# A change to a kernel

A Trainium2 kernel in raw Bass. Each change is traced through the code before it is run; then its result is given, and at the end why.

## The inputs

From the reference program:

~~~python
kernel_name = 'mk_gnn_resnorm_d2_gnn_r32_9633d2'
~~~

The reference program's inputs, by name, type and shape:

~~~text
x: float32 [3125, 16]
src: int32 [100000]
dst: int32 [100000]
L0_gnn_W1: float32 [64, 32]
L0_gnn_b1: float32 [64]
L0_gnn_W2: float32 [16, 64]
L0_gnn_b2: float32 [16]
L1_gnn_W1: float32 [16, 32]
L1_gnn_b1: float32 [32]
L1_gnn_gamma: float32 [32]
L1_gnn_beta: float32 [32]
L1_gnn_W2: float32 [32, 16]
L1_gnn_b2: float32 [16]
~~~

## The kernel

This version passes the check below. Parts that the changes do not touch are left out, as marked.

~~~python
import concourse.bass as bass
from concourse import mybir
from contextlib import ExitStack
F32 = mybir.dt.float32
BF16 = mybir.dt.bfloat16
F16 = mybir.dt.float16
I32 = mybir.dt.int32
ALU = mybir.AluOpType
ACT = mybir.ActivationFunctionType
AX = mybir.AxisListType
SP = mybir.EngineType.SP
DVE = mybir.EngineType.DVE
P = 128
N_NODES = 3125
N_EDGES = 100000
D = 16
HID0 = 64
HID1 = 32
LO = 8
NB = -(-(N_NODES + 1) // LO)
NT = -(-NB // P)
TAIL = NB - (NT - 1) * P
PAD = N_NODES
QLO = 64
NQ = -(-(NB * LO) // QLO)
G = 4
NCH = -(-N_EDGES // (P * G)) * G
NG = NCH // G
RT = -(-NCH // P)
HG = 16
LN_EPS = 1e-5
WG = 32
WH = 16
NH = 2 * NG
LANES = 128
NHI = -(-NB * LO // LANES)
NKEY = NHI * WH
NA = NB * LO + WH
NBLK = 7
BLK = -(-NB * LO // NBLK)
WROW = 2 * HID0 + D
SPLIT = 3
PIECES = 8
KSRC = 6 * D
KDST = SPLIT * WG
YS = PIECES * D // 2
FROW = YS + D
NPAIR = NG // 2
SLOTS = 4
TURNS = NPAIR // SLOTS
GP = 2
FRING = 16
MAX_COUNT = 256
KR = (N_NODES - (NT - 1) * P * LO) // LO
def gnn(nc, x, src, dst, w0_in, b0_in, w0_out, b0_out, w1, b1, gamma, beta, w2, b2, consts, out):
    with ExitStack() as ctx:
        def sb(name, shape, dt=F32):
            return ctx.enter_context(nc.sbuf_tensor(name, shape, dt))
        def sem(name):
            return ctx.enter_context(nc.semaphore(name))
# ... lines 61 to 78 left out
        h_base = sb("h_base", [P, NH], I32)
# ... lines 80 to 82 left out
        zeros = sb("zeros", [P, P])
# ... lines 84 to 104 left out
        t_n = sb("t_n", [P, NT * LO, D])
        st = sb("st", [P, 4, NT * LO])
        al = sb("al", [P, NB])
        h_al = sb("h_al", [P, 2, NB])
        hc_al = sb("hc_al", [P, 2, NB])
        bn = sb("bn", [P, 8])
        stage = ExitStack()
        def esb(name, shape, dt=F32):
            return stage.enter_context(nc.sbuf_tensor(name, shape, dt))
        lo_stage = esb("lo_stage", [P, 16])
        oh_lo = esb("oh_lo", [P, 8, 2, LANES], BF16)
        oh_key = esb("oh_key", [P, 4, 2, NKEY], BF16)
        cnt_stage = esb("cnt_stage", [P, 4, NKEY], BF16)
        stage.close()
        y_hl = esb("y_hl", [P, NHI, D])
        r_hl = esb("r_hl", [P, NHI, D])
        y3 = esb("y3", [P, NHI, 3, D], BF16)
        agg3 = esb("agg3", [3 * D, NBLK * BLK])
        ctx.enter_context(stage.pop_all())
        room = ExitStack()
        stage = room
        node_i = esb("node_i", [P, 2, NCH], I32)
        a_f = esb("a_f", [P, 2, NCH])
        b_f = esb("b_f", [P, 2, NCH])
        dst_rel = esb("dst_rel", [P, NCH])
        f_win = esb("f_win", [P, 2 * SLOTS, WROW], BF16)
        stage = ExitStack()
# ... lines 132 to 159 left out
        prod = esb("prod", [P, G * 2, D])
# ... lines 161 to 164 left out
        dots = esb("dots", [P, G * 2])
        oh_a = esb("oh_a", [P, 2, G * 2, LO])
        m8 = esb("m8", [P, 2, G * 2, LO, D])
        RING = 4
        oh_b = esb("oh_b", [P, RING, NB])
        stage.close()
        f_rows = esb("f_rows", [P, SLOTS, 2 * G, FROW + D])
        f_stage = esb("f_stage", [P, SLOTS, 2 * G], I32)
        f_xT = esb("f_xT", [P, 2, G * P], BF16)
        f_ohT = esb("f_ohT", [P, 2 * SLOTS, G * P], BF16)
        f_dst = esb("f_dst", [P, 2 * SLOTS, G * P], BF16)
        f_hid = esb("f_hid", [P, 2, G * P])
        f_sq = esb("f_sq", [P, 2, 4 * G, D])
# ... lines 178 to 182 left out
        f_dots = esb("f_dots", [P, 4 * G])
        f_oha = esb("f_oha", [P, 2 * G, LO])
        f_m8 = esb("f_m8", [P, 2, 2 * G, LO, D])
        f_ohd = esb("f_ohd", [P, 2, 2 * G, WG])
        f_ohb = esb("f_ohb", [P, FRING, NB])
        acc_dst = esb("acc_dst", [D, NB * LO + WG])
        stage.close()
        room.close()
        counts = sb("counts", [P, NHI, NA], BF16)
        counts_f = counts[:, :, :].rearrange("p h n -> p (h n)").bitcast(F32)
        NZ = NHI * NA // 2
        ZP = NZ // 3
        hist_d = nc.dram_tensor("hist_d", (2, NQ * QLO), F32, kind="Internal").ap()
        table = [nc.dram_tensor(f"table{k}", (NB * LO, w), F32, kind="Internal").ap()
                 for k, w in enumerate((2 * D, D, D))]
        f_table = nc.dram_tensor("f_table", (NB * LO, FROW), F32, kind="Internal").ap()
        w_rows = nc.dram_tensor("w_rows", (SPLIT, NB * LO + WG, WROW), BF16, kind="Internal").ap()
        dst_d = nc.dram_tensor("dst_d", (NCH * P,), BF16, kind="Internal").ap()
        g_base_d = nc.dram_tensor("g_base_d", (NG,), I32, kind="Internal").ap()
        h_base_d = nc.dram_tensor("h_base_d", (NH,), I32, kind="Internal").ap()
        banks = [ctx.enter_context(nc.psum_tensor(f"bank{i}", [P, 512], F32)) for i in range(8)]
# ... lines 204 to 222 left out
        dve_fast = sem("dve_fast")
# ... lines 224 to 256 left out
        acc_ready = [sem(f"acc_ready{k}") for k in range(4)]
        al_ready = [sem(f"al_ready{k}") for k in range(5)]
        nl_ready = [sem(f"nl_ready{k}") for k in range(4)]
        root_in = [sem(f"root_in{k}") for k in range(3)]
        root_out = [sem(f"root_out{k}") for k in range(3)]
# ... lines 262 to 304 left out
        zeroed = sem("zeroed")
# ... lines 306 to 308 left out
        c_ps = sem("c_ps")
        dst_added = sem("dst_added")
        c_sb = sem("c_sb")
        c_added = sem("c_added")
# ... lines 313 to 317 left out
        PROJ_OUT = 16 * (2 * SPLIT + 1)
# ... lines 319 to 321 left out
            def load(dst_ap, src_ap, which=None):
                which = which or loaded
                n_loads[which] = n_loads.get(which, 0) + 16
                nc.sync.dma_start(dst_ap, src_ap).then_inc(which, 16)
# ... lines 326 to 391 left out
            def store_table(k, tile):
                sync.wait_ge(tab_ready[k], 1 if k else 2)
                nc.sync.dma_start(table[k][0:m, :].rearrange("(t b a) f -> b t (a f)", b=P, a=LO),
                                  tile[:, 0:NT - 1, :]).then_inc(tab_out[k], 16)
                nc.sync.dma_start(table[k][m:NB * LO, :].rearrange("(b a) f -> b (a f)", a=LO),
                                  tile[0:TAIL, NT - 1, :]).then_inc(tab_out[k], 16)
# ... lines 398 to 414 left out
                def windows(i, slots):
                    n = 2 * len(slots)
                    _, bases = nc.values_load_multi_w_load_instructions(
                        g_base[0:1, bass.ds(i * (2 * SLOTS) + GP, n)], engines=(SP,), min_val=0, max_val=NB * LO - 1)
                    for q in range(n):
                        sync.wait_ge(f_front, i * (2 * SLOTS) + q + 1)
                        sync.nop(nofuse=True)
                        nc.sync.dma_start(f_win[0:KDST, q, :], w_rows[:, bass.ds(bases[q], WG), :]).then_inc(f_in[q], 16)
                        nc.sync.dma_start(f_dst[0:KDST, q, :],
                                          dst_d[bass.ds(i * (2 * SLOTS * G * P) + q * G * P, G * P)].unsqueeze(0)
                                          .to_broadcast([KDST, G * P])).then_inc(f_in[q], 16)
# ... lines 426 to 446 left out
        def _(pool):
# ... lines 448 to 452 left out
            for t in range(NT):
                w = min(P, NB - t * P)
                k = slice(t * LO, (t + 1) * LO)
                nc.gpsimd.tensor_tensor(w_proj_f[0:w, k, :], w_proj_f[0:w, k, :], part_t[0:w, 0, k, :], ALU.subtract).then_inc(pool_step, 1)
                pool.wait_ge(pool_step, 3 * t + 1)
                nc.gpsimd.tensor_copy(part_t[0:w, 1, k, :], w_proj_f[0:w, k, :]).then_inc(pool_step, 1)
                pool.wait_ge(pool_step, 3 * t + 2)
                nc.gpsimd.tensor_tensor(part_t[0:w, 2, k, :], w_proj_f[0:w, k, :], part_t[0:w, 1, k, :], ALU.subtract).then_inc(pool_step, 1)
            pool.wait_ge(pool_step, 3 * NT)
            nc.gpsimd.memset(no_rows[:, :], 0.0).then_inc(parts_ready, 1)
            pool.wait_ge(parts, 1)
            pool.wait_ge(f_tab_out, 32)
# ... lines 465 to 467 left out
            with pool.If(fast > 0):
                for _ in range(SLOTS):
                    pool.sem_inc(f_free, 1)
                def gather(i, m):
                    j = i * SLOTS + m
                    pool.wait_ge(f_free, j + 1)
                    nc.gpsimd.tensor_copy(f_stage[:, m, :], node_i[:, 0, bass.ds(j * (2 * G), 2 * G)]).then_inc(f_staged, 1)
                    pool.wait_ge(f_staged, j + 1)
                    pool.nop(nofuse=True)
                    for c in range(2 * G):
                        nc.gpsimd.indirect_dma_start(
                            out=f_rows[:, m, c, 0:FROW], out_offset=None, in_=f_table,
                            in_offset=bass.IndirectOffsetOnAxis(ap=f_stage[:, m, c:c + 1], axis=0)
                        ).then_inc(f_gath[m], 16)
                with pool.Fori(0, TURNS) as i:
                    for m in range(SLOTS):
                        gather(i, m)
                for m in range(NPAIR - TURNS * SLOTS):
                    gather(TURNS, m)
                pool.wait_ge(acc_ready[3], 1)
                pool.wait_ge(dst_added, 1)
                nc.gpsimd.memset(counts_f[:, 0:ZP], 0.0).then_inc(zeroed, 1)
                for _ in range(8):
                    pool.sem_inc(c_lo, 1)
                with pool.Fori(0, NH // 8) as i:
                    pool.wait_ge(c_lo, i * 8 + 8)
                    pool.nop(nofuse=True)
                    nc.gpsimd.tensor_copy(lo_stage[:, :], lo_f[:, bass.ds(i * 16, 16)]).then_inc(c_los, 1)
                    pool.wait_ge(c_los, i + 1)
                    pool.nop(nofuse=True)
                    for r in range(8):
                        pool.wait_ge(c_ps, i * 8 + r + 1)
                        pool.nop(nofuse=True)
                        nc.gpsimd.tensor_scalar(oh_lo[:, r, 0, :], iota_k[:, 0:LANES], lo_stage[:, 2 * r:2 * r + 1], None,
                                                ALU.is_equal).then_inc(c_lo, 1)
            with pool.Else():
                for u in range(2):
                    pool.sem_inc(g_free_dve, 1)
                with pool.Fori(0, NG // 2) as i:
                    for u in range(2):
                        pool.wait_ge(turned, 2 * i + u + 1)
                        nc.gpsimd.tensor_copy(idx_stage[:, u, :, :],
                                              node_i[:, :, bass.ds(i * (2 * G) + u * G, G)]).then_inc(staged, 1)
                        pool.wait_ge(staged, 2 * i + u + 1)
                        pool.nop(nofuse=True)
# ... lines 513 to 520 left out
                for k in range(2):
# ... lines 522 to 524 left out
                    with pool.Fori(0, NG // 2) as i:
                        for u in range(2):
                            pool.wait_ge(l_free[k], 2 * i + u + 1)
                            nc.gpsimd.tensor_copy(idx_stage[:, u, 0, :],
                                                  node_i[:, 0, bass.ds(i * (2 * G) + u * G, G)]).then_inc(l_staged[k], 1)
                            pool.wait_ge(l_staged[k], 2 * i + u + 1)
                            pool.nop(nofuse=True)
# ... lines 532 to 537 left out
        def _(act):
            def front(n, u):
                act.wait_ge(turned, 2 * n + u + 1)
                nc.scalar.activation(xT[:, u, :], p_tr[u][0:64, :], ACT.Copy).then_inc(x_ready, 1)
                act.wait_ge(pre_ready, 2 * n + u - 1)
                nc.scalar.activation(hidT[:, u, :], p_hid[u][:, :], ACT.Relu,
                                     bias=bias_hid[:, 0:1]).then_inc(hid_ready, 1)
            act.wait_ge(xa_ps, 1)
            nc.scalar.activation(xa[:, :], misc[:, 0:NB], ACT.Copy).then_inc(xa_sb, 1)
            for t in range(NT):
                w = min(P, NB - t * P)
                for h in range(2):
                    k = t * LO + 4 * h
                    act.wait_ge(proj_ps, 2 * t + h + 1)
                    ps = p_tr[h][0:w, :].rearrange("p (a n) -> p a n", a=4)
                    nc.scalar.activation(w_table[0:w, 0, k:k + 4, 0:2 * HID0], ps, ACT.Copy)
                    nc.scalar.activation(w_proj_f[0:w, k:k + 4, :], ps, ACT.Copy).then_inc(win_w, 1)
            act.wait_ge(deg_ready, 1)
            nc.scalar.activation(dinv[:, :, :], dinv[:, :, :], ACT.Sqrt).then_inc(deg_root, 1)
            act.wait_ge(loaded, n_loads[loaded])
            act.wait_ge(flag_ready, 1)
            act.wait_ge(proj_out, PROJ_OUT)
            act.wait_ge(f_tab_out, 32)
            act.wait_ge(tab_out[0], 32)
            fast = act.value_load(flag[0:1, 0:1], min_val=0, max_val=1)
            def rows_out(i, m):
                j = i * SLOTS + m
                for gg in range(2):
                    act.wait_ge(f_turned, j * 2 + gg + 1)
                    turned_b = p_tr[gg][:, 0:G * P // 2].bitcast(BF16)
                    nc.scalar.activation(f_xT[0:KSRC, gg, :], turned_b[0:KSRC, :], ACT.Copy)
                    nc.scalar.activation(f_ohT[KSRC:P, 2 * (m % SLOTS) + gg, :], turned_b[KSRC:P, :], ACT.Copy).then_inc(f_xready, 1)
            def fast_front(i, m, ahead=True):
                j, w = i * SLOTS + m, m % 2
                for gg in range(2):
                    act.wait_ge(f_pre, j * 2 + gg + 1)
                    nc.scalar.activation(f_hid[:, gg, :], p_hid[gg][:, :], ACT.Relu,
                                         bias=bias_hid[:, 0:1]).then_inc(f_relu, 1)
                if ahead:
                    rows_out(i, m + 1)
                act.wait_ge(f_ref, j + 1)
                nc.scalar.activation(f_rows[:, m, :, FROW:FROW + D],
                                     p_ref[w][:, 4 * G * D:6 * G * D].rearrange("p (c f) -> p c f", f=D), ACT.Copy).then_inc(f_sqr, 1)
                act.wait_ge(f_sqd, j + 1)
                nc.scalar.activation(f_sq[:, w, :, :], p_ref[w][:, 0:4 * G * D].rearrange("p (c f) -> p c f", f=D),
                                     ACT.Square).then_inc(f_sqr, 1)
            with act.If(fast > 0):
                rows_out(0, 0)
                with act.Fori(0, TURNS) as i:
                    for m in range(SLOTS):
                        fast_front(i, m)
                for m in range(NPAIR - TURNS * SLOTS):
                    fast_front(TURNS, m, TURNS * SLOTS + m + 1 < NPAIR)
                def counts_out(i):
                    for r in range(8):
                        act.wait_ge(c_ps, i * 8 + r + 9)
                        act.nop(nofuse=True)
                        act.wait_ge(c_added, i * 8 + r + 1)
                        nc.scalar.activation(cnt_stage[:, r % 4, :], banks[r][:, 0:NKEY], ACT.Copy).then_inc(c_sb, 1)
                with act.Fori(0, NH // 8) as i:
                    counts_out(i)
            with act.Else():
                with act.Fori(0, NG // 2) as i:
                    front(i + 1, 0)
                    front(i + 1, 1)
            def root(k):
                act.wait_ge(root_in[k], 1)
                nc.scalar.activation(st[:, 2, :], st[:, 2, :], ACT.Sqrt).then_inc(root_out[k], 1)
            def product(k):
                with act.If(fast > 0):
                    for blk in range(1, NBLK, 2):
                        act.wait_ge(sp_ps[k], blk + 1)
                        nc.scalar.activation(agg3[:, blk * BLK:(blk + 1) * BLK], banks[blk][0:3 * D, 0:BLK],
                                             ACT.Copy).then_inc(sp_act[k], 1)
            root(0)
            product(0)
            act.wait_ge(root_in[1], 1)
            nc.scalar.activation(bn[:, 3:4], bn[:, 3:4], ACT.Sqrt).then_inc(root_out[1], 1)
            act.wait_ge(bn_ready, 1)
            for h in range(2):
                nc.scalar.activation(h_al[:, h, :], hc_al[:, h, :], ACT.Relu, scale=bn[:, 5:6],
# ... lines 619 to 622 left out
        def _(vec):
            counted = {dve: 0, dve_fast: 0, dve_general: 0}
            def step(ins, at=None, on=dve):
                counted[on] += 1
                ins.then_inc(on, 1)
                vec.wait_ge(on, counted[on] if at is None else at[0] * at[1] + counted[on])
            def tick(ins, on):
                counted[on] += 1
                ins.then_inc(on, 1)
            def settle(on, at=None):
                vec.wait_ge(on, counted[on] if at is None else at[0] * at[1] + counted[on])
            V = nc.vector
            def cover(tiles):
                for tile, value in tiles:
                    ins = V.memset(tile[tuple(slice(None) for _ in tile.shape)], value)
                return ins
# ... lines 639 to 671 left out
            def part_of_node(mask, shift, to):
                if shift is None:
                    step(V.tensor_scalar(part_i[:, :, :], node_i[:, :, :], mask, None, ALU.bitwise_and))
                else:
                    step(V.tensor_scalar(part_i[:, :, :], node_i[:, :, :], shift, None, ALU.logical_shift_right))
                step(V.tensor_copy(to[:, :, :], part_i[:, :, :]))
# ... lines 678 to 759 left out
            def bcast(t):
                return t.unsqueeze(2).to_broadcast([P, G * 2, D])
# ... lines 762 to 796 left out
            def one_hots(n, r0, sides, chunk, ready, used):
                for c in range(G):
                    for s in sides:
                        r = r0 % RING
                        vec.wait_ge(used, n + r0)
                        V.tensor_scalar(oh_b[:, r, :], iota_b, b_f[:, s, bass.ds(chunk + c, 1)], None,
                                        ALU.is_equal).then_inc(ready, 1)
                        r0 += 1
                return r0
            def fb(t):
                return t.unsqueeze(2).to_broadcast([P, 4 * G, D])
            def dst_one_hots(i, m, gg):
                q, turn = 2 * (m % SLOTS) + gg, i + m // SLOTS
                vec.wait_ge(f_in[q], turn * 32 + 32)
                V.tensor_scalar(f_ohT[0:KDST, q, :], f_dst[0:KDST, q, :], lane32[0:KDST, :], None, ALU.is_equal).then_inc(f_ohdt, 1)
            def add_window(j, w, gg, base):
                vec.wait_ge(f_wadd, j * 2 + gg + 1)
                k = 2 * (1 - w) + gg
                V.tensor_tensor(acc_dst[:, bass.ds(base, WG)], acc_dst[:, bass.ds(base, WG)],
                                misc[0:D, k * WG:(k + 1) * WG], ALU.add).then_inc(f_wadd, 1)
            def src_one_hot(j, m, c):
                vec.wait_ge(f_ohu, j * (2 * G) + c + 1)
                V.tensor_scalar(f_ohb[:, (m * 2 * G + c) % FRING, :], iota_b, b_f[:, 0, bass.ds(j * (2 * G) + c, 1)], None,
                                ALU.is_equal).then_inc(f_oh, 1)
# ... lines 821 to 878 left out
            def add_bases(i, n):
                _, bases = nc.values_load_multi_w_load_instructions(
                    g_base[0:1, bass.ds(i * (2 * SLOTS), n)], engines=(DVE,), min_val=0, max_val=NB * LO - 1)
                return bases
            def half_one_hots(i, r):
                h = i * 8 + r
                vec.wait_ge(c_ps, h + 5)
                for c in range(2):
                    V.tensor_scalar(oh_key[:, r % 4, c, :], iota_h[:, :], key_f[:, bass.ds(h * 2 + c, 1)], None,
                                    ALU.is_equal)
                V.tensor_scalar(oh_lo[:, r % 8, 1, :], iota_h[:, 0:LANES], lo_f[:, bass.ds(h * 2 + 1, 1)], None,
                                ALU.is_equal).then_inc(c_key, 1)
            def half_add(i, r, base):
                h = i * 8 + r
                vec.wait_ge(c_sb, h + 9)
                vec.wait_ge(c_added, h + 4)
                V.tensor_tensor(counts[:, :, bass.ds(base, WH)], counts[:, :, bass.ds(base, WH)],
                                cnt_stage[:, r % 4, :].rearrange("p (h d) -> p h d", d=WH), ALU.add).then_inc(c_added, 1)
            def half_bases(i):
                _, bases = nc.values_load_multi_w_load_instructions(
                    h_base[0:1, bass.ds(i * 8, 8)], engines=(DVE,), min_val=0, max_val=NB * LO - 1)
                return bases
            def nodes_from(bank, on):
                w = (NT - 1) * LO
                V.tensor_copy(s_n[:, 0:w, :], bank[:, 0:w * D].rearrange("p (c f) -> p c f", f=D))
                step(V.tensor_copy(s_n[0:TAIL, w:w + LO, :],
                                   bank[0:TAIL, w * D:(w + LO) * D].rearrange("p (c f) -> p c f", f=D)), on=on)
            def to_nodes(k):
                vec.wait_ge(acc_ready[k], 1)
                V.tensor_copy(al[:, :], acc[:, 0:NB]).then_inc(al_ready[k], 1)
                vec.wait_ge(nl_ready[k], 1)
                nodes_from(misc, dve_general)
            FSP = 9
            SPG = 13
            with vec.If(fast > 0):
                step(V.memset(acc_dst[:, :], 0.0), on=dve_fast)
                for _ in range(2):
                    vec.sem_inc(f_done, 1)
                    vec.sem_inc(f_sqd, 1)
                vec.sem_inc(f_wadd, 1)
                for m in range(2):
                    for gg in range(2):
                        dst_one_hots(0, m, gg)
                before = counted[dve_fast]
                with vec.Fori(0, TURNS) as i:
                    bases = add_bases(i, 2 * SLOTS)
                    for m in range(SLOTS):
                        fast_pair(i, m, True, bases[2 * m:2 * m + 2], (i, SLOTS * FSP))
                assert counted[dve_fast] == before + SLOTS * FSP, counted[dve_fast] - before
                counted[dve_fast] = before + TURNS * SLOTS * FSP
# ... lines 929 to 933 left out
                for gg in range(2):
                    add_window(NPAIR, NPAIR % 2, gg, bases[2 * rest + gg])
                vec.wait_ge(acc_ready[3], 1)
                V.tensor_copy(al[:, :], acc[:, 0:NB]).then_inc(al_ready[0], 1)
                vec.wait_ge(nl_ready[0], 1)
                nodes_from(misc, dve_fast)
                vec.wait_ge(dst_nl, 1)
                w = (NT - 1) * LO
                V.tensor_tensor(s_n[:, 0:w, :], s_n[:, 0:w, :], p_ref[0][:, 0:w * D].rearrange("p (c f) -> p c f", f=D), ALU.add)
                V.tensor_tensor(s_n[0:TAIL, w:w + LO, :], s_n[0:TAIL, w:w + LO, :],
                                p_ref[0][0:TAIL, w * D:(w + LO) * D].rearrange("p (c f) -> p c f", f=D),
                                ALU.add).then_inc(dst_added, 1)
                vec.wait_ge(dst_added, 1)
                V.memset(counts_f[:, ZP:NZ], 0.0)
                vec.wait_ge(zeroed, 1)
                for _ in range(4):
                    vec.sem_inc(c_added, 1)
                half_one_hots(0, 0)
                half_one_hots(0, 1)
                with vec.Fori(0, NH // 8 - 1) as i:
                    bases = half_bases(i)
                    for r in range(8):
                        half_one_hots(i, r + 2)
                        half_add(i, r, bases[r])
                i = NH // 8 - 1
                bases = half_bases(i)
                for r in range(8):
                    if r < 6:
                        half_one_hots(i, r + 2)
                    half_add(i, r, bases[r])
                step(V.memset(y_hl[:, :, :], 0.0), on=dve_fast)
            with vec.Else():
                step(V.tensor_copy(bias_rep[:, :, :].rearrange("p (g s) f -> p g (s f)", s=2),
                                   bias_ref[:, :, :].rearrange("p s f -> p (s f)").unsqueeze(1).to_broadcast([P, 2 * G, 2 * D])), on=dve_general)
                before = counted[dve_general]
                with vec.Fori(0, NG // 2) as i:
                    for u in range(2):
# ... lines 971 to 976 left out
            def nbc(t):
                return t.unsqueeze(2).to_broadcast([P, NT * LO, D])
            def layer_norm(k, to, last=None):
                step(V.tensor_reduce(st[:, 0, :], s_n[:, :, :], AX.X, ALU.add))
                step(V.tensor_scalar(st[:, 1, :], st[:, 0, :], 1.0 / D, None, ALU.mult))
                step(V.tensor_tensor(s_n[:, :, :], s_n[:, :, :], nbc(st[:, 1, :]), ALU.subtract))
                step(V.tensor_tensor(t_n[:, :, :], s_n[:, :, :], s_n[:, :, :], ALU.mult))
                step(V.tensor_reduce(st[:, 0, :], t_n[:, :, :], AX.X, ALU.add))
                V.tensor_scalar(st[:, 2, :], st[:, 0, :], 1.0 / D, LN_EPS, ALU.mult, ALU.add).then_inc(root_in[k], 1)
                vec.wait_ge(root_out[k], 1)
                step(V.reciprocal(st[:, 3, :], st[:, 2, :]))
                ins = V.tensor_tensor(to[:, :, :], s_n[:, :, :], nbc(st[:, 3, :]), ALU.mult)
                if last is None:
                    step(ins)
                else:
                    ins.then_inc(last, 1)
            step(V.tensor_tensor(s_n[:, :, :], s_n[:, :, :], d0, ALU.mult))
            step(V.tensor_tensor(s_n[:, :, :], s_n[:, :, :], x_n[:, :, :], ALU.add))
            step(V.scalar_tensor_tensor(s_n[:, :, :].rearrange("p c f -> p (c f)"),
                                        s_n[:, :, :].rearrange("p c f -> p (c f)"), 0.0,
                                        x_n[:, :, :].rearrange("p c f -> p (c f)"), ALU.max, ALU.add))
            layer_norm(0, x1_n)
            V.tensor_tensor(y_n[:, :, :], x1_n[:, :, :], d1, ALU.mult).then_inc(tab_ready[1], 1)
            vec.wait_ge(tab_ready[1], 1)
            def aggregate(k):
                with vec.Fori(0, NG // 2) as i:
                    for u in range(2):
                        chunk = i * (2 * G) + u * G
                        V.tensor_tensor(oh_a[:, u, 0:G, :], a_f[:, 1, bass.ds(chunk, G)].unsqueeze(2).to_broadcast([P, G, LO]),
                                        iota_b[:, 0:LO].unsqueeze(1).to_broadcast([P, G, LO]), ALU.is_equal).then_inc(l_oha[k], 1)
                        vec.wait_ge(l_oha[k], i * 2 + u + 1)
                        vec.wait_ge(l_gathered[k][u], i * (16 * G) + 16 * G)
                        V.tensor_tensor(m8[:, u, 0:G, :, :], oh_a[:, u, 0:G, :].unsqueeze(3).to_broadcast([P, G, LO, D]),
                                        g_xy[:, u, :, 0, 0:D].unsqueeze(2).to_broadcast([P, G, LO, D]),
                                        ALU.mult).then_inc(l_ready[k], 1)
                        vec.wait_ge(l_ready[k], 2 * i + u + 1)
                        V.tensor_copy(st[0:1, 0, 0:1], st[0:1, 1, 0:1]).then_inc(l_free[k], 1)
                        one_hots(i * (2 * G) + 1, u * G, (1,), chunk, l_oh[k], l_ohu[k])
            def product(k):
                vec.wait_ge(hl_in[k], 32)
                step(V.tensor_copy(y3[:, :, 0, :], y_hl[:, :, :]), on=dve_fast)
                step(V.tensor_tensor(r_hl[:, :, :], y_hl[:, :, :], y3[:, :, 0, :], ALU.subtract), on=dve_fast)
                step(V.tensor_copy(y3[:, :, 1, :], r_hl[:, :, :]), on=dve_fast)
                V.tensor_tensor(y3[:, :, 2, :], r_hl[:, :, :], y3[:, :, 1, :], ALU.subtract).then_inc(y3_ready[k], 1)
                for blk in range(0, NBLK, 2):
                    vec.wait_ge(sp_ps[k], blk + 1)
                    V.tensor_copy(agg3[:, blk * BLK:(blk + 1) * BLK], banks[blk][0:3 * D, 0:BLK]).then_inc(sp_sb[k], 1)
                vec.wait_ge(nl_ready[k + 1], 1)
                nodes_from(misc, dve_fast)
            def sum_over_edges(k):
                with vec.If(fast > 0):
                    product(k)
                with vec.Else():
                    aggregate(k)
                    to_nodes(k + 1)
# ... lines 1032 to 1040 left out
            def zero_padding(t):
                for a in range(N_NODES - (NB - 1) * LO, LO):
                    r = (a - 4) * HID1
                    ins = V.memset(t[r:r + HID1, 1, NB - 1:NB], 0.0)
                step(ins)
# ... lines 1046 to 1076 left out
        def _(pe):
            M = nc.tensor.matmul
# ... lines 1079 to 1114 left out
            def turn(i, m):
                slot, time = m % SLOTS, i + m // SLOTS
                pe.wait_ge(f_gath[slot], time * (16 * 2 * G) + 16 * 2 * G)
                pe.nop(nofuse=True)
                for gg in range(2):
                    out_b = p_tr[gg][:, 0:G * P // 2].bitcast(BF16)
                    for c in range(G):
                        ins = nc.tensor.transpose(out_b[:, c * P:(c + 1) * P],
                                                  f_rows[:, slot, gg * G + c, 0:YS].bitcast(BF16), ident_b[:, :])
                    ins.then_inc(f_turned, 1)
            def fast_front(i, m, ahead=True):
                j, w, slot = i * SLOTS + m, m % 2, m % SLOTS
                for gg in range(2):
                    q = 2 * slot + gg
                    pe.wait_ge(f_ohdt, j * 2 + gg + 1)
                    pe.wait_ge(f_xready, j * 2 + gg + 1)
                    M(p_hid[gg][:, :], w_all[0:KSRC, :], f_xT[0:KSRC, gg, :], start=True, stop=False)
                    M(p_hid[gg][:, :], f_win[:, q, 0:2 * HID0], f_ohT[:, q, :], start=False, stop=True).then_inc(f_pre, 1)
                pe.wait_ge(f_done, j + 1)
                for gg in range(2):
                    q = 2 * slot + gg
                    for c in range(G):
                        k = 4 * G * D + (gg * G + c) * D
                        ins = M(p_ref[w][:, k:k + D], f_ohT[:, q, c * P:(c + 1) * P], f_win[:, q, 2 * HID0:WROW],
                                start=True, stop=True)
                    ins.then_inc(f_front, 1)
                if ahead:
                    turn(i, m + 1)
            def reflections(j, w, c):
                if c == 0:
                    M(p_ref[w][:, 0:4 * G * D], ones3[:, :], bias3[:, :], start=True, stop=False, skip_group_check=True)
                if c % G == 0:
                    pe.wait_ge(f_relu, j * 2 + c // G + 1)
                ins = M(p_ref[w][:, c * 2 * D:(c + 1) * 2 * D], f_hid[:, c // G, (c % G) * P:(c % G + 1) * P], w_ref[:, :],
                        start=False, stop=(c == 2 * G - 1), skip_group_check=True)
                if c == 2 * G - 1:
                    ins.then_inc(f_ref, 1)
            def scatter_windows(j, w):
                pe.wait_ge(f_mready, j + 1)
                for gg in range(2):
                    k = 2 * w + gg
                    for c in range(gg * G, gg * G + G):
                        ins = M(misc[0:D, k * WG:(k + 1) * WG], f_msg[:, w, 2 * c + 1, :], f_ohd[:, w, c, :],
                                start=(c % G == 0), stop=(c % G == G - 1))
                ins.then_inc(f_winps, 1)
            def scatter_chunk(j, m, c):
                pe.wait_ge(f_oh, j * (2 * G) + c + 1)
                M(acc[:, 0:NB], f_m8[:, m % 2, c, :, :].rearrange("p a f -> p (a f)"), f_ohb[:, (m * 2 * G + c) % FRING, :],
                  start=False, stop=False, skip_group_check=True).then_inc(f_ohu, 1)
            def count_half(i, r):
                h = i * 8 + r
                pe.wait_ge(c_sb, h + 1)
                pe.wait_ge(c_lo, h + 9)
                pe.wait_ge(c_key, h + 1)
                for c in range(2):
                    ins = M(banks[r][:, 0:NKEY], oh_lo[:, r, c, :], oh_key[:, r % 4, c, :], start=(c == 0), stop=(c == 1))
                ins.then_inc(c_ps, 1)
            def front(n, u):
                pe.wait_ge(gathered[u], n * (16 * 2 * G))
                pe.nop(nofuse=True)
                for c in range(G):
                    ins = nc.tensor.transpose(p_tr[u][0:64, c * P:(c + 1) * P],
                                              g_xy[:, u, c, :, :].rearrange("p s f -> p (s f)"), ident)
                ins.then_inc(turned, 1)
                pe.wait_ge(x_ready, 2 * n + u - 1)
                M(p_hid[u][:, :], w_hid[:, :], xT[:, u, :], start=True, stop=True).then_inc(pre_ready, 1)
                pe.wait_ge(v_taken, 2 * n + u - 1)
                pe.wait_ge(hid_ready, 2 * n + u - 1)
                for c in range(G):
                    ins = M(p_ref[u][:, c * 2 * D:(c + 1) * 2 * D], hidT[:, u, c * P:(c + 1) * P], w_ref[:, :],
                            start=True, stop=True)
                ins.then_inc(ref_ready, 1)
            def scatter(n, u, i):
                pe.wait_ge(m_ready, 2 * n + u - 1)
                for c in range(2 * G):
                    k = u * 2 * G + c
                    r = k % RING
                    pe.wait_ge(oh_ready, i * (2 * 2 * G) + k + 1)
                    ins = M(acc[:, 0:NB], m8[:, u, c, :, :].rearrange("p a f -> p (a f)"), oh_b[:, r, :],
                            start=False, stop=False, skip_group_check=True)
                    ins.then_inc(oh_used, 1)
            def clear():
                return M(acc[:, 0:NB], zeros[:, :], iota_b, start=True, stop=False, skip_group_check=True)
            def close(k):
                M(acc[:, 0:NB], zeros[:, :], iota_b, start=False, stop=True, skip_group_check=True).then_inc(acc_ready[k], 1)
            def to_tiles(bank, src_t, done):
                for t in range(NT):
                    w = min(P, NB - t * P)
                    ins = nc.tensor.transpose(bank[0:w, t * P:(t + 1) * P], src_t[:, t * P:t * P + w], ident)
                ins.then_inc(done, 1)
            pe.wait_ge(flag_ready, 1)
            fast = pe.value_load(flag[0:1, 0:1], min_val=0, max_val=1)
            with pe.If(fast > 0):
# ... lines 1208 to 1219 left out
                def front_and_scatter(i, m, ahead=True):
                    j = i * SLOTS + m
                    fast_front(i, m, ahead)
                    scatter_windows(j - 2, m % 2)
                    for c in range(2 * G):
                        scatter_chunk(j - 2, m - 2, c)
                        reflections(j, m % 2, c)
# ... lines 1227 to 1236 left out
                close(3)
                pe.wait_ge(f_wadd, NG + 3)
                for t in range(NT):
                    w = min(P, NB - t * P)
                    for a in range(LO):
                        k = t * P * LO + a
                        ins = nc.tensor.transpose(p_ref[0][0:w, (t * LO + a) * D:(t * LO + a + 1) * D],
                                                  acc_dst[:, k:k + LO * (w - 1) + 1:LO], ident[0:D, 0:D])
                ins.then_inc(dst_nl, 1)
                pe.wait_ge(al_ready[0], 1)
                to_tiles(misc, al, nl_ready[0])
                for _ in range(8):
                    pe.sem_inc(c_ps, 1)
                    pe.sem_inc(c_sb, 1)
                with pe.Fori(0, NH // 8) as i:
                    for r in range(8):
                        count_half(i, r)
            with pe.Else():
                clear()
                for r in range(RING):
                    pe.sem_inc(oh_used, 1)
                for u in range(2):
                    pe.sem_inc(turned, 1)
# ... lines 1260 to 1273 left out
            def aggregate(k):
                clear()
                for r in range(RING):
                    pe.sem_inc(l_ohu[k], 1)
                with pe.Fori(0, NG // 2) as i:
                    for u in range(2):
                        pe.wait_ge(l_ready[k], 2 * i + u + 1)
                        for c in range(G):
                            j = u * G + c
                            r = j % RING
                            pe.wait_ge(l_oh[k], i * (2 * G) + j + 1)
                            ins = M(acc[:, 0:NB], m8[:, u, c, :, :].rearrange("p a f -> p (a f)"), oh_b[:, r, :],
                                    start=False, stop=False, skip_group_check=True)
                            ins.then_inc(l_ohu[k], 1)
                close(k + 1)
            def product(k):
                pe.wait_ge(y3_ready[k], 1)
                if k == 0:
                    pe.wait_ge(c_added, NH + 4)
                for blk in range(NBLK):
                    for hi in range(NHI):
                        ins = M(banks[blk][0:3 * D, 0:BLK], y3[:, hi, :, :].rearrange("p s f -> p (s f)"),
                                counts[:, hi, blk * BLK:(blk + 1) * BLK], start=(hi == 0), stop=(hi == NHI - 1))
                    ins.then_inc(sp_ps[k], 1)
                pe.wait_ge(sp_sb[k], (NBLK + 1) // 2)
                pe.wait_ge(sp_act[k], NBLK // 2)
                for t in range(NT):
                    w = min(P, NB - t * P)
                    for a in range(LO):
                        n0 = t * P * LO + a
                        ins = M(misc[0:w, (t * LO + a) * D:(t * LO + a + 1) * D], agg3[:, n0:n0 + LO * (w - 1) + 1:LO],
                                same_feat[0:3 * D, :], start=True, stop=True)
                ins.then_inc(nl_ready[k + 1], 1)
            def sum_over_edges(k):
                with pe.If(fast > 0):
                    product(k)
                with pe.Else():
                    aggregate(k)
                    pe.wait_ge(al_ready[k + 1], 1)
                    to_tiles(misc, al, nl_ready[k + 1])
# ... lines 1314 to 1334 left out
def kernel(**inputs):
# ... lines 1336 to 1341 left out
    shape_consts = _np.concatenate([
        _np.eye(P), lane[:, None] % HID1 == lane[None, :] % HID1, lane[:, None] % 32,
        lane[:, None] % D == _np.arange(D)[None, :],
        lane[:, None] // (SPLIT * D) == _np.arange(SPLIT)[None, :], _np.tile(_np.arange(NKEY), (P, 1)),
# ... lines 1346 to 1355 left out
    for name, a in given.items():
        a = _np.ascontiguousarray(a)
        arrays[f"in_{name}"] = a
        args.append(nc.dram_tensor(f"in_{name}", a.shape, _mybir.dt.from_np(a.dtype), kind="ExternalInput").ap())
    args.append(nc.dram_tensor("out_0", (N_NODES, D), F32, kind="ExternalOutput").ap())
# ... lines 1361 to 1364 left out
~~~

## The check

Each version is built for the chip and then run in the instruction-level simulator with its race detector on. The run must end, and the outputs must be finite and agree with the reference within bounds. A version can fail by a data race, a semaphore race, a deadlock, NaN or inf, wrong values, a read of memory that it has not written, or a refusal by the build. The simulator fills memory that was never written with NaN and refuses most reads of bytes that still belong to an earlier tile.

## Change 1, to the kernel above

~~~diff
--- before.py
+++ after.py
@@ -1,6 +1,7 @@
 import concourse.bass as bass
 from concourse import mybir
 from contextlib import ExitStack
+import math
 F32 = mybir.dt.float32
 BF16 = mybir.dt.bfloat16
 F16 = mybir.dt.float16
@@ -108,17 +109,21 @@
         h_al = sb("h_al", [P, 2, NB])
         hc_al = sb("hc_al", [P, 2, NB])
         bn = sb("bn", [P, 8])
+        y_hl = t_n[:, 0:NHI, :]
+        r_hl = hc_al[:, :, :].rearrange("p h b -> p (h b)")[:, 0:NHI * D].rearrange("p (h f) -> p h f", f=D)
+        y3 = (h_al[:, :, :].rearrange("p h b -> p (h b)")[:, 0:NHI * SPLIT * D // 2].bitcast(BF16)
+              .rearrange("p (h s f) -> p h s f", s=SPLIT, f=D))
         stage = ExitStack()
+        words = {}
         def esb(name, shape, dt=F32):
+            size = (2 if dt in (BF16, F16) else 4) * math.prod(shape[1:])
+            words[stage] = words.get(stage, 0) + -(-size // 64) * 16
             return stage.enter_context(nc.sbuf_tensor(name, shape, dt))
         lo_stage = esb("lo_stage", [P, 16])
         oh_lo = esb("oh_lo", [P, 8, 2, LANES], BF16)
         oh_key = esb("oh_key", [P, 4, 2, NKEY], BF16)
         cnt_stage = esb("cnt_stage", [P, 4, NKEY], BF16)
         stage.close()
-        y_hl = esb("y_hl", [P, NHI, D])
-        r_hl = esb("r_hl", [P, NHI, D])
-        y3 = esb("y3", [P, NHI, 3, D], BF16)
         agg3 = esb("agg3", [3 * D, NBLK * BLK])
         ctx.enter_context(stage.pop_all())
         room = ExitStack()
@@ -168,6 +173,7 @@
         RING = 4
         oh_b = esb("oh_b", [P, RING, NB])
         stage.close()
+        words[stage] = 0
         f_rows = esb("f_rows", [P, SLOTS, 2 * G, FROW + D])
         f_stage = esb("f_stage", [P, SLOTS, 2 * G], I32)
         f_xT = esb("f_xT", [P, 2, G * P], BF16)
@@ -186,12 +192,14 @@
         f_ohd = esb("f_ohd", [P, 2, 2 * G, WG])
         f_ohb = esb("f_ohb", [P, FRING, NB])
         acc_dst = esb("acc_dst", [D, NB * LO + WG])
+        edge_words = words[room] + words[stage]
         stage.close()
         room.close()
         counts = sb("counts", [P, NHI, NA], BF16)
         counts_f = counts[:, :, :].rearrange("p h n -> p (h n)").bitcast(F32)
-        NZ = NHI * NA // 2
-        ZP = NZ // 3
+        words_end = NHI * NA // 2
+        share = edge_words // 2
+        shares = ((0, share), (share, share + share // 2), (share + share // 2, edge_words))
         hist_d = nc.dram_tensor("hist_d", (2, NQ * QLO), F32, kind="Internal").ap()
         table = [nc.dram_tensor(f"table{k}", (NB * LO, w), F32, kind="Internal").ap()
                  for k, w in enumerate((2 * D, D, D))]
@@ -486,7 +494,7 @@
                     gather(TURNS, m)
                 pool.wait_ge(acc_ready[3], 1)
                 pool.wait_ge(dst_added, 1)
-                nc.gpsimd.memset(counts_f[:, 0:ZP], 0.0).then_inc(zeroed, 1)
+                nc.gpsimd.memset(counts_f[:, shares[0][0]:shares[0][1]], 0.0).then_inc(zeroed, 1)
                 for _ in range(8):
                     pool.sem_inc(c_lo, 1)
                 with pool.Fori(0, NH // 8) as i:
@@ -560,6 +568,9 @@
             act.wait_ge(f_tab_out, 32)
             act.wait_ge(tab_out[0], 32)
             fast = act.value_load(flag[0:1, 0:1], min_val=0, max_val=1)
+            def clear_counts(k):
+                a, b = shares[k]
+                nc.scalar.activation(counts_f[:, a:b], zeros[:, 0:1].to_broadcast([P, b - a]), ACT.Copy).then_inc(zeroed, 1)
             def rows_out(i, m):
                 j = i * SLOTS + m
                 for gg in range(2):
@@ -588,6 +599,18 @@
                         fast_front(i, m)
                 for m in range(NPAIR - TURNS * SLOTS):
                     fast_front(TURNS, m, TURNS * SLOTS + m + 1 < NPAIR)
+                act.wait_ge(acc_ready[3], 1)
+                act.wait_ge(dst_added, 1)
+                clear_counts(1)
+            with act.Else():
+                with act.Fori(0, NG // 2) as i:
+                    front(i + 1, 0)
+                    front(i + 1, 1)
+            def root(k):
+                act.wait_ge(root_in[k], 1)
+                nc.scalar.activation(st[:, 2, :], st[:, 2, :], ACT.Sqrt).then_inc(root_out[k], 1)
+            def build_counts():
+                clear_counts(2)
                 def counts_out(i):
                     for r in range(8):
                         act.wait_ge(c_ps, i * 8 + r + 9)
@@ -596,15 +619,10 @@
                         nc.scalar.activation(cnt_stage[:, r % 4, :], banks[r][:, 0:NKEY], ACT.Copy).then_inc(c_sb, 1)
                 with act.Fori(0, NH // 8) as i:
                     counts_out(i)
-            with act.Else():
-                with act.Fori(0, NG // 2) as i:
-                    front(i + 1, 0)
-                    front(i + 1, 1)
-            def root(k):
-                act.wait_ge(root_in[k], 1)
-                nc.scalar.activation(st[:, 2, :], st[:, 2, :], ACT.Sqrt).then_inc(root_out[k], 1)
             def product(k):
                 with act.If(fast > 0):
+                    if k == 0:
+                        build_counts()
                     for blk in range(1, NBLK, 2):
                         act.wait_ge(sp_ps[k], blk + 1)
                         nc.scalar.activation(agg3[:, blk * BLK:(blk + 1) * BLK], banks[blk][0:3 * D, 0:BLK],
@@ -888,16 +906,14 @@
                                     ALU.is_equal)
                 V.tensor_scalar(oh_lo[:, r % 8, 1, :], iota_h[:, 0:LANES], lo_f[:, bass.ds(h * 2 + 1, 1)], None,
                                 ALU.is_equal).then_inc(c_key, 1)
+            def half_base(i, r):
+                return vec.value_load(h_base[0:1, bass.ds(i * 8 + r, 1)], min_val=0, max_val=NB * LO - 1)
             def half_add(i, r, base):
                 h = i * 8 + r
                 vec.wait_ge(c_sb, h + 9)
                 vec.wait_ge(c_added, h + 4)
                 V.tensor_tensor(counts[:, :, bass.ds(base, WH)], counts[:, :, bass.ds(base, WH)],
                                 cnt_stage[:, r % 4, :].rearrange("p (h d) -> p h d", d=WH), ALU.add).then_inc(c_added, 1)
-            def half_bases(i):
-                _, bases = nc.values_load_multi_w_load_instructions(
-                    h_base[0:1, bass.ds(i * 8, 8)], engines=(DVE,), min_val=0, max_val=NB * LO - 1)
-                return bases
             def nodes_from(bank, on):
                 w = (NT - 1) * LO
                 V.tensor_copy(s_n[:, 0:w, :], bank[:, 0:w * D].rearrange("p (c f) -> p c f", f=D))
@@ -911,7 +927,6 @@
             FSP = 9
             SPG = 13
             with vec.If(fast > 0):
-                step(V.memset(acc_dst[:, :], 0.0), on=dve_fast)
                 for _ in range(2):
                     vec.sem_inc(f_done, 1)
                     vec.sem_inc(f_sqd, 1)
@@ -919,6 +934,8 @@
                 for m in range(2):
                     for gg in range(2):
                         dst_one_hots(0, m, gg)
+                V.memset(acc_dst[:, :], 0.0)
+                step(V.memset(counts_f[:, edge_words:words_end], 0.0), on=dve_fast)
                 before = counted[dve_fast]
                 with vec.Fori(0, TURNS) as i:
                     bases = add_bases(i, 2 * SLOTS)
@@ -944,24 +961,6 @@
                                 p_ref[0][0:TAIL, w * D:(w + LO) * D].rearrange("p (c f) -> p c f", f=D),
                                 ALU.add).then_inc(dst_added, 1)
                 vec.wait_ge(dst_added, 1)
-                V.memset(counts_f[:, ZP:NZ], 0.0)
-                vec.wait_ge(zeroed, 1)
-                for _ in range(4):
-                    vec.sem_inc(c_added, 1)
-                half_one_hots(0, 0)
-                half_one_hots(0, 1)
-                with vec.Fori(0, NH // 8 - 1) as i:
-                    bases = half_bases(i)
-                    for r in range(8):
-                        half_one_hots(i, r + 2)
-                        half_add(i, r, bases[r])
-                i = NH // 8 - 1
-                bases = half_bases(i)
-                for r in range(8):
-                    if r < 6:
-                        half_one_hots(i, r + 2)
-                    half_add(i, r, bases[r])
-                step(V.memset(y_hl[:, :, :], 0.0), on=dve_fast)
             with vec.Else():
                 step(V.tensor_copy(bias_rep[:, :, :].rearrange("p (g s) f -> p g (s f)", s=2),
                                    bias_ref[:, :, :].rearrange("p s f -> p (s f)").unsqueeze(1).to_broadcast([P, 2 * G, 2 * D])), on=dve_general)
@@ -996,6 +995,7 @@
                                         s_n[:, :, :].rearrange("p c f -> p (c f)"), 0.0,
                                         x_n[:, :, :].rearrange("p c f -> p (c f)"), ALU.max, ALU.add))
             layer_norm(0, x1_n)
+            V.memset(y_hl, 0.0)
             V.tensor_tensor(y_n[:, :, :], x1_n[:, :, :], d1, ALU.mult).then_inc(tab_ready[1], 1)
             vec.wait_ge(tab_ready[1], 1)
             def aggregate(k):
@@ -1012,12 +1012,29 @@
                         vec.wait_ge(l_ready[k], 2 * i + u + 1)
                         V.tensor_copy(st[0:1, 0, 0:1], st[0:1, 1, 0:1]).then_inc(l_free[k], 1)
                         one_hots(i * (2 * G) + 1, u * G, (1,), chunk, l_oh[k], l_ohu[k])
+            def build_counts():
+                for _ in range(4):
+                    vec.sem_inc(c_added, 1)
+                vec.wait_ge(zeroed, 3)
+                half_one_hots(0, 0)
+                half_one_hots(0, 1)
+                with vec.Fori(0, NH // 8 - 1) as i:
+                    for r in range(8):
+                        half_one_hots(i, r + 2)
+                        half_add(i, r, half_base(i, r))
+                i = NH // 8 - 1
+                for r in range(8):
+                    if r < 6:
+                        half_one_hots(i, r + 2)
+                    half_add(i, r, half_base(i, r))
             def product(k):
                 vec.wait_ge(hl_in[k], 32)
                 step(V.tensor_copy(y3[:, :, 0, :], y_hl[:, :, :]), on=dve_fast)
                 step(V.tensor_tensor(r_hl[:, :, :], y_hl[:, :, :], y3[:, :, 0, :], ALU.subtract), on=dve_fast)
                 step(V.tensor_copy(y3[:, :, 1, :], r_hl[:, :, :]), on=dve_fast)
                 V.tensor_tensor(y3[:, :, 2, :], r_hl[:, :, :], y3[:, :, 1, :], ALU.subtract).then_inc(y3_ready[k], 1)
+                if k == 0:
+                    build_counts()
                 for blk in range(0, NBLK, 2):
                     vec.wait_ge(sp_ps[k], blk + 1)
                     V.tensor_copy(agg3[:, blk * BLK:(blk + 1) * BLK], banks[blk][0:3 * D, 0:BLK]).then_inc(sp_sb[k], 1)
@@ -1245,12 +1262,6 @@
                 ins.then_inc(dst_nl, 1)
                 pe.wait_ge(al_ready[0], 1)
                 to_tiles(misc, al, nl_ready[0])
-                for _ in range(8):
-                    pe.sem_inc(c_ps, 1)
-                    pe.sem_inc(c_sb, 1)
-                with pe.Fori(0, NH // 8) as i:
-                    for r in range(8):
-                        count_half(i, r)
             with pe.Else():
                 clear()
                 for r in range(RING):
@@ -1286,9 +1297,17 @@
                                     start=False, stop=False, skip_group_check=True)
                             ins.then_inc(l_ohu[k], 1)
                 close(k + 1)
+            def build_counts():
+                for _ in range(8):
+                    pe.sem_inc(c_ps, 1)
+                    pe.sem_inc(c_sb, 1)
+                with pe.Fori(0, NH // 8) as i:
+                    for r in range(8):
+                        count_half(i, r)
             def product(k):
                 pe.wait_ge(y3_ready[k], 1)
                 if k == 0:
+                    build_counts()
                     pe.wait_ge(c_added, NH + 4)
                 for blk in range(NBLK):
                     for hi in range(NHI):
~~~

### Trace

1. Hunks in order.
 - `import math`.
 - `y_hl`, `r_hl`, `y3` become views of `t_n`, `hc_al`, `h_al`, and their own allocations go. `agg3` stays.
 - `words` sums the bytes of each stage, giving `edge_words`. `NZ`/`ZP` become `words_end`/`shares`.
 - Pool clears share 0. ACT gains `clear_counts(1)` after `dst_added` and `clear_counts(2)` in `build_counts`, all counted on `zeroed`.
 - The histogram loops on ACT, DVE and PE (`c_ps`, `c_sb`, `c_key`, `c_added`, `cnt_stage`, `counts`, banks 0..7) move into `product(0)`.
 - `half_bases` becomes one `half_base` load per half.
 - `acc_dst` is zeroed later, and DVE zeroes `counts_f[edge_words:words_end]` early.
 - `y_hl` is zeroed after `layer_norm(0)`.

2. Sizes. NB = 391, NT = 4, NHI = 25, NKEY = 400, NA = 3144, BLK = 447. NCH = 784, NG = 196, NH = 392.

3. Do the three views fit?
 - `t_n` has 32 rows of 16 and `y_hl` needs 25.
 - `hc_al` has 782 words and `r_hl` needs 400.
 - `h_al` has 782 words and `y3` needs 25*48/2 = 600.
 All fit.

4. Is `t_n` still in use when `y_hl` is zeroed? Inside `layer_norm(0)` the last read of `t_n` is the second `tensor_reduce`, and its `step` waits. The memset precedes the `y_n` multiply that increments `tab_ready[1]`, and VectorE is strict FIFO. The load counted by `hl_in` is in lines left out, as are the later users of `h_al` and `hc_al`. On ACT, the printed write of `h_al` follows `product(0)` and `bn_ready`, so no conflict shows there.

5. Do the semaphore counts of the moved loops still meet?
 - PE adds 8 to `c_ps` and `c_sb`, DVE adds 4 to `c_added`, and Pool adds 8 to `c_lo`.
 - First half, h = 0: DVE needs `c_ps` >= 5 and has 8. PE needs `c_sb` >= 1, `c_lo` >= 9, `c_key` >= 1. Pool supplies `c_lo` once `c_ps` >= 1. ACT then needs `c_ps` >= 9, and `half_add` needs `c_sb` >= 9 and `c_added` >= 4.
 - Last half, h = 391: ACT needs `c_ps` >= 400, which is 8 + 392. PE's final wait is NH + 4 = 396, which is 4 + 392.
 - `zeroed` reaches 3 from Pool, ACT, ACT. DVE publishes `y3_ready` before its own `build_counts`, so PE gets in.
 No cycle appears.

6. Are the clears legal and ordered? ACT copies a broadcast of `zeros[:, 0:1]`, fp32 SBUF to SBUF, which ScalarE may do. Shares 0 to 2 cover 0 to `edge_words`, the early DVE memset covers the rest, and `step` settles it. `vec.wait_ge(zeroed, 3)` stands before the first `c_key`, so no count reaches `counts` before the clears end. Setup buffers that might reach past `edge_words` are partly in lines left out and are not guessed at.

7. Where does `counts` now sit? The stage that holds `lo_stage`, `oh_lo`, `oh_key`, `cnt_stage` is closed, and the following allocations reuse its start.
 - `lo_stage`: 16*4 = 64 B.
 - `oh_lo`: 8*2*128*2 = 4096 B.
 - `oh_key`: 4*2*400*2 = 6400 B.
 - `cnt_stage`: 4*400*2 = 3200 B, from 10560 to 13760.
 Before the change the same start was reserved by 1600 + 1600 + 2400 + 12516 = 18116 B (`y_hl`, `r_hl`, `y3`, `agg3`), which covers 13760. After it only `agg3` remains: 3129*4 = 12516, rounded to 12544.
 `room` therefore opens at 12544, and after `room.close()` so does `counts`; the clears themselves assume that `counts` starts where the room started.

8. Does the overlap hit live data? Bytes 12544 to 13760 belong both to `cnt_stage` and to `counts`: 1216 B, or 608 bf16 values, which are `counts[:, 0, 0:608]`. Inside `cnt_stage` the cut is at byte 1984. Slot 2 spans 1600 to 2400, so its elements 192 to 399 are `counts[:, 0, 0:208]`. Slot 3 is `counts[:, 0, 208:608]`. Both buffers live together throughout the histogram. `node_i`, which also starts there, is no longer read by then.

9. Is the collision ordered by any line? For h = 2, ACT waits `c_ps` >= 11 and `c_added` >= 3. `c_added` starts at 4, so no add has to be done. ACT then writes `cnt_stage[:, 2, :]`.
 Meanwhile DVE runs `half_add` for h = 0 and 1, writing `counts[:, :, base:base+16]`. With 392 halves over 3125 nodes, bases should advance about 8 per half, so these early windows would lie near nodes 0 to 24, inside slot 2's part.
 Adds 0 and 1 wait for `c_sb` >= 9 and 10, counts that ACT's write for h = 2 does not precede. Nothing orders them against that write.

10. A later trip, h = 35, is slot 3. ACT waits only `c_added` >= 36, so add 31 is done and adds 32 to 34 may run, at bases near 260 to 272, inside slot 3's 208 to 607. ACT's store again crosses DVE's read and write. By the last trip, h = 391, windows are near node 3100, beyond the overlap, yet each ACT write to slots 2 and 3 has kept replacing finished counts for hi = 0.

11. Could the layout differ, so that the overlap vanishes? `stage.pop_all()` only moves `agg3` into `ctx`; it adds no bytes. No printed allocation stands between `agg3` and `node_i`. Some lines after `f_win` are left out, but they come after the room's start.

12. Forecast. `cnt_stage` slots 2 and 3 share bytes with `counts[:, 0, 0:608]`, and ACT's `cnt_stage` write and DVE's `counts` add are unordered from the first trip. The histogram would also come out wrong, but the unordered accesses are met first, in the loop itself, by the race detector. A data race is the forecast, wrong values the runner-up.

Verdict before the run: it fails with a data race (chance of passing: 6 in 100).

### Result

The version failed with a data race.

~~~text
RaceCondition: Single-core race (core 0)
WRITE(cnt_stage) without proper synchronization with prior op WRITE(counts) which is DVE instruction #3156, but this WRITE is only synchronized with DVE instructions through #3155.
Prior Instruction I-2820 : DVE TensorTensor out=[dt.bfloat16@counts_set:R[DVE_tmp_2823][[78600, 128], [3144, 25], [1, 16]]] in=[dt.bfloat16@counts_set:R[DVE_tmp_2823][[78600, 128], [3144, 25], [1, 16]], dt.bfloat16@cnt_stage_set:[[1600, 128], [1, 400]]] op=AluOpType.add  update:S[c_added]++1
Current Instruction I-1247 : ACT Activation wait:S[c_added]>=R[Activation_tmp_1244] out=[dt.bfloat16@cnt_stage_set+800:[[1600, 128], [1, 400]]] in=[dt.float32@bank2_set:[[512, 128], [1, 400]], 0, 1, 0] func=ActivationFunctionType.Copy  update:S[c_sb]++1
~~~

## Trying a fix

Steps 7 to 9 found it: the ACT write at `cnt_stage` element 800 from `bank2` is slot 2, over byte 12544, where `counts` starts. ACT is synchronized through DVE #3155, not add #3156. The allocation must reach 13760; padding there moves both room and `counts`.

~~~diff
--- before.py
+++ after.py
@@ -125,4 +125,5 @@
         cnt_stage = esb("cnt_stage", [P, 4, NKEY], BF16)
         stage.close()
+        esb("stage_gap", [P, words[stage] - NBLK * BLK])
         agg3 = esb("agg3", [3 * D, NBLK * BLK])
         ctx.enter_context(stage.pop_all())
~~~

`words[stage]` is 3440 there, so the gap holds 311 words, 1248 bytes rounded. With 12544 for `agg3`, room and `counts` start at 13792, above 13760 and below the old 18116, so space suffices. `edge_words` is unchanged, since it sums other stages. The moved `agg3` still overlaps the histogram buffers, but is written only after `sp_ps`, behind all counts. The main risk is a hidden fault in the views of `t_n`, `h_al` and `hc_al`, whose other users are partly left out. Chance of passing: 81 in 100.

The patched version passed the check.

The run confirms that opening the room past `cnt_stage` ends the overlap, and that the views of `t_n`, `h_al` and `hc_al` hold in the simulator; the patched version was not run on a chip. The patch cures the fault and adds no ordering. It gives up 1248 bytes per partition to `stage_gap`, which no line reads or writes, and its width would go negative if the histogram buffers shrank below `NBLK * BLK` words.

## Why change 1 failed

The rule is in the code: two buffers whose contents are needed at the same time need bytes of their own, whatever orders their accesses; here some of the accesses were unordered as well. `stage.close()` frees the histogram buffers for reuse while the loops still use them, so only what is allocated next can cover them. Before the change 18144 bytes did so, with each size rounded up; that cover was the sole protection. The 18116 of step 7 and of the try leaves that rounding out, though 12544 has it; the comparison with 13760 comes out the same. A chip would be harmed, since ACT overwrites finished counts in any order.

The trace in hindsight. The forecast was right, by the right cause. Steps 7 to 9 decided it: 13760 bytes against 12544, the cut at byte 1984 of `cnt_stage`, and a wait on `c_added` already met by the initial 4. Step 10 counts one add too many: ACT's wait on `c_ps` also puts its write for h = 35 after the one-hots of half 35, and these follow add 32 on DVE, so only adds 33 and 34 are unordered with it. The advance of about 8 nodes per half, in steps 9 and 10, is a guess: the lines that fill `h_base` are left out. Step 1 says that `words` "sums the bytes"; it sums 4-byte words, each size rounded up to 64 bytes, which is why `edge_words` can index `counts_f`. Step 4 rested on left-out lines for `hl_in`. The wrong histogram named in step 12 was not run; the patched version lacks that overlap. Its pass with the same loops supports step 5's counts, and steps 4 and 6 in the simulator only.

To carry over. When buffers that padded a region closed and reopened with an `ExitStack` are moved elsewhere, add up in bytes what still covers the closed buffers, and check whether the next tensor lands on any that are still used.
